# A change to a kernel

A Trainium2 kernel in raw Bass. Each change is traced through the code before it is run; then its result is given, and at the end why.

## The inputs

The reference program's inputs, by name, type and shape:

~~~text
x: float32 [64, 64, 128]
ctx_1024: float32 [64, 64, 128]
mask_Bx1x1xS2_bf1: bool [64, 1, 1, 64]
g_xattn: float32 [2]
g_ffn: float32 [2]
L0_xattn_Wq: float32 [128, 128]
L0_xattn_bq: float32 [128]
L0_xattn_Wqa: float32 [128, 16]
L0_xattn_bqa: float32 [16]
L0_xattn_Wk: float32 [128, 128]
L0_xattn_bk: float32 [128]
L0_xattn_Wka: float32 [128, 16]
L0_xattn_bka: float32 [16]
L0_xattn_Wv: float32 [128, 128]
L0_xattn_bv: float32 [128]
L0_xattn_Wt: float32 [128, 128]
L0_xattn_bt: float32 [128]
L0_xattn_Wp: float32 [128, 128]
L0_xattn_bp: float32 [128]
L0_ffn_W_router: float32 [128, 8]
L0_ffn_b_router: float32 [8]
L0_ffn_W1: float32 [8, 128, 512]
L0_ffn_b1: float32 [8, 512]
L0_ffn_W2: float32 [8, 512, 128]
L0_ffn_b2: float32 [8, 128]
L1_xattn_Wq: float32 [128, 128]
L1_xattn_Wk: float32 [128, 128]
L1_xattn_Wv: float32 [128, 128]
L1_xattn_Wo: float32 [128, 128]
L1_ffn_router_w: float32 [8, 128]
L1_ffn_w1: float32 [8, 128, 512]
L1_ffn_w2: float32 [8, 512, 128]
~~~

## The kernel

This version passes the check below. Parts that the changes do not touch are left out, as marked.

~~~python
from contextlib import ExitStack
import concourse.bass as bass
from concourse import mybir
ALU = mybir.AluOpType
ACT = mybir.ActivationFunctionType
F32 = mybir.dt.float32
F16 = mybir.dt.float16
U32 = mybir.dt.uint32
I32 = mybir.dt.int32
U8 = mybir.dt.uint8
AX = mybir.AxisListType.X
ds = bass.ds
P = 128
D = 128
SEQ = 64
NB = 64
NTOK = NB * SEQ
NT = NTOK // P
CT_TILES = 4
CHUNK = CT_TILES * P
NC = NTOK // CHUNK
# ... lines 22 to 26 left out
E, FF, TOPK = 8, 512, 2
FC = FF // P
SLOTS = NTOK * TOPK
TILE = 256
CAP = NTOK + TILE
ROW16 = 2 * D + 4
TILES = (SLOTS // TILE + E, SLOTS // TILE)
FIX0 = E * CAP
XS_ROWS = E * CAP + E * TILE
DUMMY = SLOTS
Y_ROWS = SLOTS + 2 * E * TILE
WSCALE = 256.0
# ... lines 39 to 47 left out
HEAD0 = 5
YCOLS = 1024
XS_LEAD = 8
# ... lines 51 to 54 left out
def build(nc, A, out):
    ctx = ExitStack()
    with ctx:
        def sb(name, shape, dt=F32):
            return ctx.enter_context(nc.sbuf_tensor(name, shape, dt))
        def sem(name):
            return ctx.enter_context(nc.semaphore(name))
        xs = [nc.dram_tensor(f"xs{l}", [XS_ROWS, ROW16 // 2], U32).ap() for l in range(2)]
        ys = [nc.dram_tensor(f"ys{l}", [Y_ROWS, D], F32).ap() for l in range(2)]
        qk_dram = [nc.dram_tensor(n, [NC, QK_ROWS, HG, CHUNK], F16).ap() for n in ("q_parts", "k_parts")]
        nmax_dram = nc.dram_tensor("max_rows", [2, HG, HG, HG * CHUNK], F16).ap()
        mask_dram = nc.dram_tensor("mask_row", [NT, P], F16).ap()
        X = sb("X", [P, NT, D + E])
        XN = sb("XN", [P, NT, D])
# ... lines 69 to 78 left out
        b1 = sb("b1", [P, E * FC])
        g4 = sb("g4", [P, 4])
        gt = sb("gt", [P, 4])
        ident = sb("ident", [P, P])
        ident16 = sb("ident16", [P, P], F16)
        tri16 = sb("tri16", [P, P], F16)
        ones16 = sb("ones16", [P, P], F16)
# ... lines 86 to 107 left out
        sel16 = sb("sel16", [P, NT, E], F16)
        cum16 = sb("cum16", [P, E], F16)
# ... lines 110 to 116 left out
        pack = sb("pack", [P, 2, CT_TILES, TOPK, ROW16], F16)
        turn = sb("turn", [1, XS_LEAD])
        zrow = sb("zrow", [P, ROW16], F16)
# ... lines 120 to 140 left out
        mask16 = sb("mask16", [NT, P], F16)
        mask_bias = sb("mask_bias", [P, NT])
        w1h = sb("w1h", [P, E * FF], F16)
        w1l = sb("w1l", [P, E * FF], F16)
        w2 = sb("w2", [P, E * FF])
        WORK = int(109.5 * 1024)
        work = sb("work", [P, WORK // 4])
        def at(kb, shape, dt=F32):
            size = {F32: 4, U32: 4, F16: 2}[dt]
            n = 1
            for s in shape:
                n *= s
            a = int(kb * 256)
            assert a + n * size // 4 <= WORK // 4, (kb, shape)
            v = work[:, a:a + n * size // 4]
            if dt is not F32:
                v = v.bitcast(dt)
            names = "abcdef"[:len(shape)]
            if len(shape) > 1:
                v = v.rearrange(f"p ({' '.join(names)}) -> p {' '.join(names)}",
                                **{k: s for k, s in zip(names[1:], shape[1:])})
            return v
# ... lines 163 to 170 left out
        g32 = at(68, [NB, 32])
# ... lines 172 to 178 left out
        centre = at(89.5, [D])
        crow_lg = at(82, [E])
        crow = at(83, [D])
        qb = at(83.5, [2])
        kb16 = at(84, [H])
        btq = at(102.5, [D])
        pq = at(84.25, [NB])
        pkv = at(84.5, [NB])
        smx = at(84.75, [H])
        ssum = at(84.85, [16])
        srec = at(84.95, [16])
        uT = at(85.5, [2, CHUNK])
        w1raw = at(90, [2, FF])
        padt = at(94, [E, 2, ROW16], F16)
        b2b = at(104, [E * D])
# ... lines 194 to 199 stand in the diff
        qmask = at(0, [2, HG, HG, CHUNK], F16)
        kmask = at(77.5, [2, HG, HG, CHUNK], F16)
        oTs = at(44, [2, 4 * SEQ])
        q3 = at(32, [2, HG, CHUNK], F16)
        k3 = w2[:, 0:3 * HG * CHUNK // 2].bitcast(F16).rearrange("p (u r n) -> p u r n", u=3, r=HG)
        rmaxq = at(48, [2, CT_TILES, H])
        nmax = at(48.5, [CT_TILES * H])
        nmax16 = at(48.75, [2, CT_TILES * H], F16)
        nmaxT = at(49, [P], F16)
        orec = at(49.25, [H])
        onorm = at(49.5, [H * DH])
        oT = at(50.5, [2, P])
        v9 = at(68, [2, CT_TILES, H, 2, DH + 1])
        xnT1 = at(40, [2, CHUNK])
        q16 = [w[:, 2 * s * CHUNK:2 * (s + 1) * CHUNK].rearrange("p (h n) -> p h n", h=2)
               for w, s in ((w1l, 0), (w1l, 1), (w1h, 0), (w1h, 1), (w1h, 2), (w1h, 3), (w1l, 2), (w1l, 3))]
        k16 = at(28, [NC, 2, CHUNK], F16)
        pack_more = at(4, [2, CT_TILES, TOPK, ROW16], F16)
        w1raw1 = w2[:, 3 * HG * CHUNK // 2:3 * HG * CHUNK // 2 + 2 * FF].rearrange("p (u n) -> p u n", u=2)
        pexp = XN[:, NT // 2:NT, :].rearrange("p (u t) d -> p u (t d)", u=2)
        PS = ctx.enter_context(nc.psum_tensor("PS", [P, 8, 512], F32))
# ... lines 221 to 223 left out
        w_late = sem("w_late")
# ... lines 225 to 232 left out
        c_ps, c_done = sem("c_ps"), sem("c_done")
        soft = {k: sem(f"soft_{k}") for k in ("logits", "shifted", "exp", "weights", "wT", "blocks", "pooled",
                                              "pooled_sb", "projected", "head_prod")}
        gsem = {k: sem(f"g_{k}") for k in ("moving", "ps", "sb")}
        v_ps, u_done = sem("v_ps"), sem("u_done")
        att_ps, x1_done = sem("att_ps"), sem("x1_done")
        gates = sem("gates")
        fold_in = sem("fold_in")
        rt = [{k: sem(f"r{l}_{k}") for k in ("xn", "mask", "rank", "rank_read", "ranked", "count", "packed")}
              for l in range(2)]
        table, gap, gap_exp = (sem(f"r_{k}") for k in ("table", "gap", "exp"))
        x_plus = sem("x_plus")
        scat = [[sem(f"scat{l}_{u}") for u in range((4, 2)[l])] for l in range(2)]
        tails = sem("tails")
        zero, filled = sem("zero"), sem("filled")
# ... lines 248 to 259 stand in the diff
        x_ff = [sem(f"x_ff{l}") for l in range(2)]
        xn3, x3t_ps, x3t_sb = sem("xn3"), sem("x3t_ps"), sem("x3t_sb")
        qk_ps, qk_hi, qk_lo = sem("qk_ps"), sem("qk_hi"), sem("qk_lo")
        qk_out = [sem(f"qk_out{u}") for u in range(2)]
        mask_rows, mask_T, mask_sb, mask_out = (sem(f"mask_{k}") for k in ("rows", "T", "sb", "out"))
        blank, xnT1_read = sem("blank"), sem("xnT1_read")
        ones_in = sem("ones_in")
        qk_in = [sem(f"qk_in{u}") for u in range(2)]
        qm_in = [sem(f"qm_in{u}") for u in range(2)]
        q_blank, k_blank = sem("q_blank"), sem("k_blank")
        n_out = sem("n_out")
        n_in = sem("n_in")
        v9_ps, v9_sb = sem("v9_ps"), sem("v9_sb")
        s_ps, s_max = sem("s_ps"), sem("s_max")
        n_ready, nT_ps, nT_sb = sem("n_ready"), sem("nT_ps"), sem("nT_sb")
        st_ps, p_done = sem("st_ps"), sem("p_done")
        av_ps, av_sb, head_ps, o_norm = (sem(k) for k in ("av_ps", "av_sb", "head_ps", "o_norm"))
        oT_ps, oT_sb, o_ps, x3_done = sem("oT_ps"), sem("oT_sb"), sem("o_ps"), sem("x3_done")
        stored = sem("stored")
# ... lines 279 to 281 left out
        y_spare.append(XN[:, NT - YCOLS // D:NT, :].rearrange("p t d -> p (t d)"))
        def y_slot(l, c):
# ... lines 284 to 288 left out
            return yc[:, c % 4, :, :, :], ff["xin"][c % 4], 32 * (before[1] + rounds[1] - 1) + 16 * (c // 4 + 1)
# ... lines 290 to 292 left out
        def wait(engine, s, value):
            if not (isinstance(value, int) and value == 0):
                engine.wait_ge(s, value)
        def expert_tiles(engine, l, step):
            for q in range(XS_LEAD):
                step(0, q)
            with engine.Fori(1, TILES[l] // XS_LEAD) as i:
                for q in range(XS_LEAD):
                    step(i, q)
        def tiles(c):
            return slice(c * CT_TILES, (c + 1) * CT_TILES)
        def cols(c):
            return slice(c * CHUNK, (c + 1) * CHUNK)
        def pair(p):
            return slice(2 * p * CT_TILES, (2 * p + 2) * CT_TILES)
# ... lines 308 to 325 left out
        NL = 4
        NW = 8
        ORDER = [s_.split() for s_ in (
# ... lines 329 to 331 left out
            "keys 1/values 1/scale 0/scale 1/attend 0/attend 1/key_logits 1/add 0/split 5/add 1/route 0/values 2/scale 2/"
            "values 3/scale 3/attend 2/attend 3/logits 1 1/exp 1 1/weights 1 1/choose 0/add 2/add 3/pool 1 1/pooled 1 1/"
            "rows 0/route 1/heads 1 1/values 4/scale 4/values 5/scale 5/attend 4/attend 5/choose 1/rows 1/add 4/add 5/"
            "values 6/scale 6/values 7/scale 7/attend 6/attend 7/split 6/route 2/choose 2/add 6/add 7/rows 2/split 7/"
# ... lines 336 to 374 left out
        def _(pool):
# ... lines 376 to 393 left out
            g.affine_select(out=tri16[:], in_=tri16[:], compare_op=ALU.is_gt, fill=0.0, base=0,
                            pattern=[[1, P]], channel_multiplier=-1)
            then(g.affine_select(out=hmask[:], in_=hmask[:], compare_op=ALU.is_ge, fill=0.0, base=0,
                                 pattern=[[-DH, H]], channel_multiplier=1))
            g.affine_select(out=hmask[:], in_=hmask[:], compare_op=ALU.is_ge, fill=0.0, base=DH - 1,
                            pattern=[[DH, H]], channel_multiplier=-1)
            g.iota(expert_i[:], [[CAP, E]], base=0, channel_multiplier=0)
            g.iota(rev_i[:], [[-1, E]], base=E, channel_multiplier=0)
            g.iota(id_tok[:], [[TOPK * P, NT], [1, TOPK]], base=0, channel_multiplier=TOPK)
            g.iota(id_pad[:], [[TILE, 2 * E], [P, 2]], base=DUMMY, channel_multiplier=1)
            g.iota(pos_i[:], [[P, 80]], base=0, channel_multiplier=0)
            g.iota(lane_i[:], [[1, 1]], base=0, channel_multiplier=1)
            then(g.iota(eidx_i[:, 1, 0:TILES[1]], [[1, E], [0, TILES[1] // E]], base=0, channel_multiplier=0))
            g.tensor_copy(expert_row[:], expert_i[:])
            g.tensor_copy(rev[:], rev_i[:])
            g.tensor_copy(pos128[:], pos_i[:])
# ... lines 410 to 416 stand in the diff
            pool.wait_ge(consts, 2)
            for e in range(2):
                g.dma_start(w1raw[:, e, :], A["w1_0"][e]).then_inc(w1_in[0][e], 16)
            g.dma_start(xs[0][FIX0:FIX0 + E * TILE, :].rearrange("(s u p) n -> p s u n", u=2, p=P),
                        padt.bitcast(U32)).then_inc(spare, 16)
            pool.wait_ge(spare, 16)
            g.tensor_copy(pid[:, :, :, D:D + 1], id_pad[:, 0:E, :].unsqueeze(3)).then_inc(consts, 1)
            def scatter(l, c, parts=range(CT_TILES), terms=range(TOPK)):
                pool.wait_ge(pack_lo, l * NC + c + 1)
                if 1 in terms:
                    pool.wait_ge(rt[l]["packed"], c + 1)
                pool.wait_ge(rt[l]["ranked"], group_of(l, c) + 1)
                for s in parts:
                    for k in terms:
                        T = c * CT_TILES + s
# ... lines 432 to 434 left out
            def experts(l):
                def step(i, q):
                    pool.wait_ge(ff["yrow"][q % 2], (i + before[l]) * (XS_LEAD // 2) + q // 2 + 1)
                    g.tensor_tensor(turn[:, q:q + 1], lane[0:1, :], lane[0:1, :], ALU.mult).then_inc(ff["turn"][0], 1)
                    for u in range(2):
                        g.indirect_dma_start(
                            ys[l], bass.IndirectOffsetOnAxis(xin[:, q, u, :].bitcast(U32)[:, D:D + 1], 0),
                            yrow[:, q, u, :], None).then_inc(ff["stored"][q], 16)
# ... lines 443 to 475 left out
            for q in range(HEAD0):
# ... lines 477 to 480 left out
            for q in range(HEAD0, HEAD):
                head_gathered(q)
            experts(1)
        def load_rows(sp, l, i_tile, q):
            for u in range(2):
                r = sp.value_load(rows_i[0:1, ds(i_tile * 2 + u, 1)], min_val=0, max_val=XS_ROWS - P)
                sp.dma_start(xin[:, q, u, :].bitcast(U32), xs[l][ds(r, P), :]).then_inc(ff["xin"][q], 16)
# ... lines 488 to 493 left out
        def _(sp):
            def parts_store(which, c, parts16, s_):
                for third, part in enumerate(QK_PARTS[which]):
                    rows = qk_dram[which][c, third * 32:(third + 1) * 32]
                    sp.dma_start(rows.rearrange("i r n -> (i r) n"), parts16[:, part, :]).then_inc(s_, 16)
# ... lines 499 to 510 left out
            sp.dma_start(b1[:], A["b1"]).then_inc(w_late, 16)
            sp.dma_start(b2b, A["b2"].partition_broadcast(P)).then_inc(w_late, 16)
            sp.dma_start(mask_u8[:], A["mask"]).then_inc(w_late, 16)
            sp.dma_start(w2[:].rearrange("p (e c d) -> p e c d", e=E, c=FC),
                         A["w2_0"].rearrange("e (c p) d -> p e c d", p=P)).then_inc(w_late, 16)
# ... lines 516 to 525 left out
            for e in range(E):
                r = sp.value_load(tail_i[0:1, e:e + 1], min_val=0, max_val=XS_ROWS - TILE)
                sp.dma_start(xs[0][ds(r, TILE), :].rearrange("(u p) n -> p u n", p=P), padt[:, e, :, :].bitcast(U32)).then_inc(tails, 16)
# ... lines 529 to 532 left out
            def experts(l):
                def step(i, q):
                    wait(sp, ff["stored"][q], (i + before[l]) * STORED)
                    load_rows(sp, l, i * XS_LEAD + q, q)
                for q in range(0 if l == 0 else HEAD, XS_LEAD):
                    step(0, q)
                with sp.Fori(1, rounds[l]) as i:
                    for q in range(XS_LEAD):
# ... lines 541 to 544 left out
                for q in range(XS_LEAD):
                    sp.wait_ge(ff["stored"][q], STORED * (before[l] + rounds[l]))
# ... lines 547 to 601 left out
            for c in range(NC):
# ... lines 603 to 608 left out
                elif c == 3:
# ... lines 610 to 621 left out
            sp.dma_start(w2[:].rearrange("p (e c d) -> p e c d", e=E, c=FC),
                         A["w2_1"].rearrange("e (c p) d -> p e c d", p=P)).then_inc(w2_in, 16)
# ... lines 624 to 632 left out
            sp.wait_ge(stored, 16 * NC)
        @block.tensor
        def _(pe):
            t = nc.tensor
            def mm(o, lhsT, rhs, start=True, stop=True):
                return t.matmul(o, lhsT, rhs, start=start, stop=stop, skip_group_check=True)
# ... lines 639 to 641 left out
            mm(PS[:, 4, 0:H], wqT, wa[:, 0, :])
            mm(PS[:, 4, D:2 * D], wtT, wp)
            mm(PS[:, 4, 2 * D:3 * D], wqT, wp)
            mm(PS[:, 5, 0:D], btq, wp)
            mm(PS[:, 5, 2 * D:2 * D + 2 * E], centre, wr[:].rearrange("p l e -> p (l e)"))
            mm(PS[:, 5, D:D + 1], wa32[:, 0, :, :].rearrange("p j h -> p (j h)"), bcol[:, 0:1]).then_inc(fold_ps, 1)
            def q_logits(c):
# ... lines 649 to 651 left out
                mm(PS[j:j + 32, 6 + c // 4, :], wqqa, xnT[:, cols(c)]).then_inc(soft["logits"], 1)
            def load(c):
# ... lines 654 to 656 left out
                for s in range(CT_TILES):
                    ins = t.transpose(PS[:, XT_BANK[c], s * P:(s + 1) * P], XN[:, c * CT_TILES + s, :], ident[:])
# ... lines 659 to 671 left out
            def fold_router():
                pe.wait_ge(gates, 2)
                for i, l in enumerate((0, 0, 0, 1)):
                    ins = mm(PS[:, 4, i * E:(i + 1) * E], foldT[:, i, :], wrc[:, l, :])
# ... lines 676 to 685 left out
            def pool_(r, a):
                src, w = ((XN, wq), (ctx_tok, wk))[r]
# ... lines 688 to 692 left out
                for T in range(a * NT // 2, (a + 1) * NT // 2):
                    ins = mm(PF[:, 1024 + T * 32:1024 + (T + 1) * 32], src[:, T, :],
# ... lines 695 to 697 left out
                mm(PS[:, 4 + a, :], w, xp[:, a * 512:(a + 1) * 512]).then_inc(soft["projected"], 1)
            def keys(a):
                pe.wait_ge(gsem["moving"], a + 1)
                mm(PS[:, 2 + a, :], wkT, gp.rearrange("p b h -> p (b h)")[:, a * 512:(a + 1) * 512])
                pqv = pq.rearrange("p (a j b) -> p a j b", a=2, j=4)
                for j in range(4):
                    ins = mm(PS[32 * j:32 * j + 32, a, 0:CB], wka_bk, pqv[:, a, j, :])
                ins.then_inc(gsem["ps"], 1)
            def key_logits(a):
                pe.wait_ge(gsem["sb"], a + 1)
                for b in range(a * NB // 2, (a + 1) * NB // 2):
                    c, bb = b // CB, b % CB
                    j = 32 * (c % 4)
                    ins = mm(PS[j:j + 32, 6 + a, bb * SEQ:(bb + 1) * SEQ], g32[:, b, :], ctT[:, b * SEQ:(b + 1) * SEQ])
                ins.then_inc(soft["logits"], 1)
            def values(c):
# ... lines 714 to 716 left out
                mm(PS[:, V_BANK[c], :], wv, ctT[:, cols(c)]).then_inc(v_ps, 1)
            def attended(c):
# ... lines 719 to 724 left out
                for s in range(CT_TILES):
                    o = attended_ps(c)[:, s // 2, s % 2, :]
                    T = c * CT_TILES + s
                    mm(o, uT[:, c % 2, s * P:(s + 1) * P], wtp, stop=False)
                    ins = mm(o, xnT[:, T * P:(T + 1) * P], wqp, start=False)
                ins.then_inc(att_ps, 1)
            def route_rank(l, p):
# ... lines 732 to 737 left out
                mm(o, ones16[:], bc(cum16[:], 1, n), stop=False)
                for back in range(1, n):
                    mm(o[:, back:n, :], ones16[:], sel[:, 0:n - back, :], start=False, stop=False)
                mm(o, tri16[:], sel, start=False).then_inc(rt[l]["rank"], 1)
            def route_total(l):
                pe.wait_ge(rt[l]["count"], GROUPS[l])
                mm(PS[:, BANK_RANK[l], TOTAL0:TOTAL0 + E], ones16[:], cum16[:]).then_inc(rt[l]["rank"], 1)
            def key_parts(c):
# ... lines 746 to 748 left out
                mm(PS[:, BANK_K[c % 2], :], wk1T, ctT[:, cols(c)]).then_inc(qk_ps, 1)
            for step, m, n in ORDER:
                if step == "load":
                    load(m)
                elif step == "table":
                    route_total(0)
                elif step == "keyparts":
                    key_parts(2 * m)
                    key_parts(2 * m + 1)
                elif step == "weights":
                    weights_transposed(m, n)
                elif step == "pool":
                    pool_(m, n)
                elif step == "keys":
                    keys(m)
                elif step == "key_logits":
                    key_logits(m)
                elif step == "fold":
                    (fold_transposed, fold_router)[m]()
                elif step == "choose":
                    route_rank(0, m)
                elif step == "values":
                    values(m)
                elif step == "attend":
                    attended(m)
# ... lines 774 to 781 stand in the diff
                    if l == 1 and q < HEAD and isinstance(i, int) and i == 0:
                        pe.wait_ge(head_in[q][0], head_in[q][1] + 32)
                    else:
                        pe.wait_ge(f["xin"][q], (i + i0) * 32 + (0 if l == 1 and q < HEAD else 32))
                    wait(pe, f["xT_sb"][v], m)
                    o = PS[:, v, 0:TILE].bitcast(F16).rearrange("p (h u n) -> p h u n", h=2, u=2)
                    for u in range(2):
                        for h in range(2):
                            ins = t.transpose(o[:, h, u, :], xin[:, q, u, h * D:(h + 1) * D], ident16[:])
                    ins.then_inc(f["xT"][v], 1)
                def up(i, q, e):
                    v, m = q % 2, (i + i0) * (XS_LEAD // 2) + q // 2
                    pe.wait_ge(f["xT_sb"][v], m + 1)
                    wait(pe, f["hid"][v], m)
                    for c in range(FC):
                        o = PF[:, (2 + 2 * v) * 512 + c * TILE:(2 + 2 * v) * 512 + (c + 1) * TILE]
                        for k, (w, h) in enumerate(((w1h, 0), (w1h, 1), (w1l, 0))):
# ... lines 799 to 811 stand in the diff
                def round_(i, first, last):
                    for q in range(XS_LEAD):
                        late = first and l == 1 and q == HEAD0 - 1
                        if q < XS_LEAD - 1:
                            if not late:
                                gather(i, q + 1)
                        elif not last:
                            gather(i + 1, 0)
                        up(i, q, expert(i * XS_LEAD + q))
                        if q >= 1:
                            down(i, q - 1, expert(i * XS_LEAD + q - 1))
                        elif not first:
                            down(i - 1, XS_LEAD - 1, expert(i * XS_LEAD - 1))
                        if late:
                            gather(i, q + 1)
                n = TILES[l] // XS_LEAD
# ... lines 828 to 832 left out
                down(n - 1, XS_LEAD - 1, expert(TILES[l] - 1))
# ... lines 834 to 836 left out
            def query_transposed(c):
# ... lines 838 to 840 left out
                for s in range(CT_TILES):
                    ins = t.transpose(PS[:, BANK_X3[c % 2], s * P:(s + 1) * P], XN[:, c * CT_TILES + s, :], ident[:])
                ins.then_inc(x3t_ps, 1)
            def query_projected(c):
# ... lines 845 to 847 left out
                mm(PS[:, BANK_Q[c % 2], :], wq1T, xnT1[:, c % 2, :]).then_inc(qk_ps, 1)
                for s in range(CT_TILES):
                    T = c * CT_TILES + s
                    ins = mm(PS[:, BANK_LG, T * E:(T + 1) * E], xnT1[:, c % 2, s * P:(s + 1) * P], wrc[:, 1, :])
# ... lines 852 to 860 left out
            def scores(T):
# ... lines 862 to 866 left out
                for b in range(2):
                    q_ = slice(s * P + b * SEQ, s * P + (b + 1) * SEQ)
                    for r in range(HG):
                        ins = mm(PF[b * SEQ:(b + 1) * SEQ, r * 256:(r + 1) * 256], q3[0:97, c % 2, r, q_],
                                 kmask[0:97, c % 2, :, r, q_])
                ins.then_inc(s_ps, 1)
            def scores_by_key(T):
# ... lines 874 to 879 left out
                for b in range(2):
                    q_ = slice(s * P + b * SEQ, s * P + (b + 1) * SEQ)
                    for r in range(HG):
                        ins = mm(PF[b * SEQ:(b + 1) * SEQ, 1024 + r * 256:1024 + (r + 1) * 256],
                                 k3[0:104, c % 3, r, q_], qmask[0:104, c % 2, :, r, q_])
                ins.then_inc(st_ps, 1)
            def weigh(T):
# ... lines 887 to 894 left out
                for r in range(HG):
                    for j in range(HG):
                        h = r * HG + j
                        ins = mm(WEIGHTED_PS[32 * j:32 * j + VB, r * SEQ:(r + 1) * SEQ],
# ... lines 899 to 901 left out
            def heads_by_query(T):
# ... lines 903 to 905 left out
                for r in range(HG):
                    for b in range(2):
                        o = HEADS_PS[b * SEQ:(b + 1) * SEQ, r * HG * (DH + 1):(r + 1) * HG * (DH + 1)]
                        ins = mm(o.rearrange("p (j n) -> p j n", j=HG), oTs[:, T % 2, r * SEQ:(r + 1) * SEQ],
# ... lines 910 to 917 left out
            def project_heads(T):
# ... lines 919 to 921 left out
                mm(PS[:, 6, 0:DE], oT[:, T % 2, :], wox[:]).then_inc(o_ps, 1)
            for g in range(G0, G1):
                if 0 <= g < NT:
                    if g == 0:
                        pe.wait_ge(qk_lo, 2 * NC)
                        pe.wait_ge(zero, 1)
                        mm(WEIGHTED_PS, zrow[:, 0:P], zrow[:, 0:HG * SEQ])
# ... lines 929 to 942 left out
                if k is not None:
# ... lines 944 to 947 left out
                    t.transpose(PS[:, 7, 0:P // 2].bitcast(F16), nmax16.rearrange("p k n -> p (k n)"), ident16[:])\
                        .then_inc(nT_ps, 1)
                k = chunk_at(g, -2)
                if k is not None:
                    pe.wait_ge(nT_sb, k + 1)
                    for s in range(CT_TILES):
                        T = k * CT_TILES + s
                        ins = mm(PS[:, 7, s * D:(s + 1) * D], ctT[:, T * P:(T + 1) * P], wv1T)
# ... lines 956 to 962 left out
        def _(act):
            a = nc.scalar
            act.wait_ge(w_in, 16 * NW)
            a.activation(gt[:], g4[:], ACT.Tanh).then_inc(gates, 1)
            def load(c):
                act.wait_ge(xt_ps, c + 1)
                a.activation(xnT[:, cols(c)], PS[:, XT_BANK[c], :], ACT.Copy).then_inc(xt_done, 1)
                act.wait_ge(c_ps, c + 1)
                a.activation(ctT[:, cols(c)], PS[:, CT_BANK[c], :], ACT.Copy).then_inc(c_done, 1)
            def fold_copied():
                act.wait_ge(fold_ps, 2)
                a.activation(foldT.rearrange("p i d -> p (i d)"), PS[:, 4, :], ACT.Copy).then_inc(gates, 1)
            def route_high(l, c):
# ... lines 976 to 978 left out
                a.activation(pack_of(l, c)[:, :, 0, 0:D], XN[:, slots(l, c), :], ACT.Copy).then_inc(pack_hi, 1)
            def route_copy(l, c):
                act.wait_ge(pack_lo, l * NC + c + 1)
                a.activation(pack_of(l, c)[:, :, 1, 0:2 * D], pack_of(l, c)[:, :, 0, 0:2 * D], ACT.Copy).then_inc(rt[l]["packed"], 1)
# ... lines 983 to 985 left out
            for step, m, n in ORDER:
                half = slice(n * 512, (n + 1) * 512)
                if step == "load":
                    load(m)
                elif step == "exp":
                    act.wait_ge(soft["shifted"], 2 * m + n + 1)
                    a.activation(se[:, half], sl[:, half], ACT.Exp, scale=float(DH) ** -0.5).then_inc(soft["exp"], 1)
                elif step == "pooled":
                    act.wait_ge(soft["pooled"], 2 * m + n + 1)
                    a.activation(xp[:, half], PS[:, 2 + n, :], ACT.Copy).then_inc(soft["pooled_sb"], 1)
                elif step == "keys":
                    act.wait_ge(gsem["ps"], m + 1)
                    act.wait_ge(consts, 2)
                    a.activation(g32[:, m * NB // 2:(m + 1) * NB // 2, 0:H], PS[:, 2 + m, :].rearrange("p (b h) -> p b h", h=H),
                                 ACT.Copy).then_inc(gsem["sb"], 1)
                elif step == "fold" and m == 0:
                    fold_copied()
                elif step == "keyparts":
                    for c in (2 * m, 2 * m + 1):
                        act.wait_ge(qk_ps, c + 1)
                        act.wait_ge(soft["head_prod"], 4)
                        a.activation(k16[:, c, 0, :], PS[:, BANK_K[c % 2], :], ACT.Copy).then_inc(qk_hi, 1)
                elif step == "choose":
                    route_exp(0, m)
                    for c in (2 * m, 2 * m + 1):
                        route_high(0, c)
                elif step == "rows":
                    for c in (2 * m, 2 * m + 1):
# ... lines 1014 to 1025 stand in the diff
                        for c in range(FC):
                            ins = a.activation(hid[:, v, c, :], PF[:, b * 512 + c * TILE:b * 512 + (c + 1) * TILE],
                                               ACT.Relu, bias=b1[:, ds(e * FC + c, 1)], scale=1 / WSCALE)
                    else:
# ... lines 1030 to 1035 stand in the diff
            a.activation(mask_bias[:], PS[:, 4, 0:NT], ACT.Copy).then_inc(mask_sb, 1)
            act.wait_ge(ff["stored"][XS_LEAD - 1], STORED * rounds[0])
            def blanked(m, s_):
                a.activation(m.rearrange("p j r n -> p (j r n)").rearrange("p (m n) -> p m n", n=2 * D),
                             bc(zrow[:, 0:2 * D], 1, HG * HG * CHUNK // (2 * D)), ACT.Copy).then_inc(s_, 1)
            for u in range(2):
                act.wait_ge(qk_out[u], PART_STORES * (NC // 2))
            for u in range(2):
                blanked(qmask[:, u, :, :, :], q_blank)
            for p in range(NP):
                for c in (2 * p, 2 * p + 1):
                    act.wait_ge(x3t_ps, c + 1)
                    if c >= 2:
                        act.wait_ge(xnT1_read, c - 1)
                    a.activation(xnT1[:, c % 2, :], PS[:, BANK_X3[c % 2], :], ACT.Copy).then_inc(x3t_sb, 1)
                for c in (2 * p, 2 * p + 1):
                    act.wait_ge(qk_ps, NC + c + 1)
                    a.activation(q16[c][:, 0, :], PS[:, BANK_Q[c % 2], :], ACT.Copy, scale=QK_SCALE[0])\
                        .then_inc(qk_hi, 1)
            act.wait_ge(mask_sb, 1)
            for g in range(G0, G1):
# ... lines 1057 to 1063 left out
                if 0 <= T < NT:
# ... lines 1065 to 1067 left out
                    a.activation(oTs[:, T % 2, :], WEIGHTED_PS, ACT.Copy).then_inc(av_sb, 1)
                T = g - 3
                if 0 <= T < NT:
# ... lines 1071 to 1073 left out
                    a.activation(oT[:, T % 2, :], TURNED_PS, ACT.Copy).then_inc(oT_sb, 1)
                k = chunk_at(g, 3 - LEAD)
                if k is not None:
# ... lines 1077 to 1079 left out
                    a.activation(nmaxT, PS[:, 7, 0:P // 2].bitcast(F16), ACT.Copy).then_inc(nT_sb, 1)
# ... lines 1081 to 1085 left out
                if k is not None:
# ... lines 1087 to 1090 left out
                    for hb in range(2):
                        ph = slice(hb * 64, hb * 64 + 64)
                        ins = a.activation(v9[ph, k % 2, :, :, hb, 0:DH].rearrange("p s h d -> p (s h) d"),
                                           PS[ph, 7, :].rearrange("p (n d) -> p n d", d=DH), ACT.Copy)
# ... lines 1095 to 1106 left out
            for c in range(NC):
                act.wait_ge(x_ff[1], c + 1)
                act.dma_start(out_rows[:, tiles(c), :], X[:, tiles(c), 0:D]).then_inc(stored, 16)
        @block.vector
        def _(dve):
# ... lines 1112 to 1117 left out
            def tt(o, x, y, op):
                return v_.tensor_tensor(o, x, y, op)
# ... lines 1120 to 1137 left out
            def norm_rows(t, slot, done):
                for s in range(t.stop - t.start):
                    T = t.start + s
                    ins = v_.tensor_scalar(XN[:, slot + s, :], X[:, T, 0:D], mv[:, T, 0:1], rstd[:, T:T + 1],
                                           ALU.subtract, ALU.mult)
# ... lines 1143 to 1148 left out
            def split_w1(l, raw, e):
                dve.wait_ge(w1_in[l][e % 2], 16 * (e // 2 + 1))
                o = slice(e * FF, (e + 1) * FF)
                link(v_.tensor_scalar(w1h[:, o], raw[:, e % 2, :], WSCALE, None, ALU.mult))
                v_.scalar_tensor_tensor(out=w1l[:, o], in0=raw[:, e % 2, :], scalar=WSCALE, in1=w1h[:, o],
                                        op0=ALU.mult, op1=ALU.subtract).then_inc(w1_lo[l], 1)
            def load(c):
                if c % 2:
                    return
                dve.wait_ge(x_in[c], 32)
                dve.wait_ge(x_in[c + 1], 32)
                norm(pair(c // 2), pair(c // 2).start, xn_done)
                if c == 0:
                    dve.wait_ge(w_in, 16 * NW)
                    dve.wait_ge(consts, 1)
                    v_.tensor_copy(wa32[:, :, :, 0:H], bc(wa[:], 2, 4)).then_inc(fold_in, 1)
                    v_.tensor_scalar(centre, ident[:], 1 / D, None, ALU.subtract)
# ... lines 1166 to 1171 stand in the diff
                    v_.tensor_copy(wrc[:].rearrange("p l e -> p (l e)"), PS[:, 5, 2 * D:2 * D + 2 * E])
                    v_.tensor_scalar(wka_bk, wa32[:, 1, 0, :], bcol[:, 1:2], None, ALU.mult)
                    link(tt(crow, PS[:, 5, 0:D], bpb[:], ALU.add))
                    v_.tensor_scalar(crow, crow, gt[:, 0:1], None, ALU.mult)
                    tt(qb[:, 0:1], PS[:, 5, D:D + 1], bacol[:, 0:1], ALU.add).then_inc(fold_in, 1)
            def fold_logits():
                dve.wait_ge(fold_ps, 3)
                link(v_.memset(wtp[:, DE:DEE], 0.0))
                v_.tensor_copy(wqp[:, DE:DEE], wrc[:, 0, :])
                v_.tensor_copy(wtp[:, D:DE], PS[:, 4, 0:E])
                v_.tensor_copy(wqp[:, D:DE], PS[:, 4, E:2 * E])
                v_.tensor_copy(wox[:, 0:D], wo1T)
                v_.tensor_copy(wox[:, D:DE], PS[:, 4, 3 * E:4 * E])
                v_.tensor_copy(crow_lg, PS[:, 4, 2 * E:3 * E]).then_inc(fold_in, 1)
            def shift(r, a):
                half = slice(a * 512, (a + 1) * 512)
                g3 = sl[:, half].rearrange("p (g l) -> p g l", l=SEQ)
                mx = smx[:, a * CB:(a + 1) * CB]
                if r == 0:
                    dve.wait_ge(soft["logits"], 4 * (a + 1))
                    dve.wait_ge(fold_in, 3)
                    link(v_.tensor_scalar(sl[:, half], PS[:, 6 + a, :], qb[:, 0:1], None, ALU.add))
# ... lines 1194 to 1198 left out
                tt(g3, g3, bc(mx, 2, SEQ), ALU.subtract).then_inc(soft["shifted"], 1)
            def weights(r, a):
                e3 = se[:, a * 512:(a + 1) * 512].rearrange("p (g l) -> p g l", l=SEQ)
                g_ = slice(a * CB, (a + 1) * CB)
# ... lines 1203 to 1206 left out
            def weight_blocks(r, a):
                dve.wait_ge(soft["wT"], 2 * r + a + 1)
                dve.wait_ge(consts, 2)
                for hb in range(2):
                    ph = slice(hb * 64, hb * 64 + 64)
# ... lines 1212 to 1215 left out
            def heads(r, a):
                dst, bias = ((pq, bcol[:, 0:1]), (pkv, bcol[:, 1:2]))[r]
                b_ = slice(a * NB // 2, (a + 1) * NB // 2)
# ... lines 1219 to 1255 left out
            def route_choose(l, p):
# ... lines 1257 to 1267 left out
                tt(wdif[:, t], rmax[:, 2, t], rmax[:, 0, t], ALU.subtract).then_inc(gap, 1)
# ... lines 1269 to 1285 left out
            def route_pack(l, c):
# ... lines 1287 to 1290 left out
                tt(pk[:, :, 0, D:2 * D], XN[:, slots(l, c), :], pk[:, :, 0, 0:D], ALU.subtract)\
                    .then_inc(pack_lo, 1)
            def route_weights(l, p):
# ... lines 1294 to 1297 left out
                g_ = gt[:, 2 + l:3 + l]
                v_.tensor_scalar(wgt[:, t, 0], wden[:, t], g_, None, ALU.mult)
                link(v_.scalar_tensor_tensor(out=wgt[:, t, 1], in0=wden[:, t], scalar=g_, in1=wexp[:, t], op0=ALU.mult, op1=ALU.mult))
            def route_table(l):
# ... lines 1302 to 1304 left out
                if l == 0:
                    link(v_.tensor_scalar(cnt_s[:], cnt[:], float(TILE - 1), None, ALU.add))
# ... lines 1307 to 1328 left out
                else:
# ... lines 1330 to 1334 left out
                    link(tt(alt, alt, row, ALU.subtract))
# ... lines 1336 to 1347 left out
            for step, m, a in ORDER:
                if step == "load":
                    load(m)
                elif step == "logits":
                    shift(m, a)
                elif step == "weights":
                    weights(m, a)
                elif step == "pool":
                    weight_blocks(m, a)
                elif step == "heads":
                    heads(m, a)
                elif step == "keys":
                    key_bias(m)
                elif step == "split":
                    split_w1(0, w1raw, m)
                elif step == "fold" and m == 1:
                    fold_logits()
                elif step == "table":
                    route_table(0)
                elif step == "route":
                    norm_scale(pair(m))
                elif step == "keyparts":
                    for c in (2 * m, 2 * m + 1):
                        dve.wait_ge(qk_hi, c + 1)
                        tt(k16[:, c, 1, :], PS[:, BANK_K[c % 2], :], k16[:, c, 0, :], ALU.subtract)\
                            .then_inc(qk_lo, 1)
                elif step == "choose":
# ... lines 1375 to 1377 left out
                elif step == "rows":
# ... lines 1379 to 1382 left out
                elif step == "scale":
                    scaled_values(m)
                elif step == "add":
                    residual(m)
            def parts_of_projection(c):
                dve.wait_ge(qk_hi, NC + c + 1)
                v_.scalar_tensor_tensor(out=q16[c][:, 1, :], in0=PS[:, BANK_Q[c % 2], :],
                                        scalar=QK_SCALE[0], in1=q16[c][:, 0, :],
                                        op0=ALU.mult, op1=ALU.subtract).then_inc(qk_lo, 1)
            def experts(l):
                f, i0 = ff, before[l]
                def parts(i, q):
                    v, m = q % 2, (i + i0) * (XS_LEAD // 2) + q // 2
                    dve.wait_ge(f["xT"][v], m + 1)
                    wait(dve, f["up"][v], m)
                    v_.tensor_copy(xgT[:, v, :, :].rearrange("p h n -> p (h n)"), PS[:, v, 0:TILE].bitcast(F16))\
                        .then_inc(f["xT_sb"][v], 1)
                def result(i, q):
# ... lines 1401 to 1407 stand in the diff
                        e = dve.value_load(eidx_i[0:1, l, ds(i * XS_LEAD + q, 1)], min_val=0, max_val=E - 1)
                        tt(yrow[:, q, :, :], y, bc(b2b[:, ds(e * D, D)], 1, 2), ALU.add).then_inc(f["biased"][0], 1)
                        dve.wait_ge(f["biased"][0], i * XS_LEAD + q + 1)
                        y = yrow[:, q, :, :]
                    for u in range(2):
# ... lines 1413 to 1435 stand in the diff
                if l == 0:
                    dve.wait_ge(y_sum, c + 1)
                else:
                    dve.wait_ge(s_, value)
# ... lines 1440 to 1445 stand in the diff
            v_.memset(kmask[:, 1, :, :, :], 0.0).then_inc(k_blank, 1)
            dve.wait_ge(w_late, 16 * NL)
            link(v_.tensor_copy(mask_f[:], mask_u8[:]))
            v_.tensor_scalar(mask16[:], mask_f[:], -1.0, -MASKED, ALU.add, ALU.mult)
            link(v_.tensor_scalar(mask_f[:], mask_f[:], -1.0, None, ALU.add))
            v_.tensor_scalar(mask_f[:], mask_f[:], BIG, None, ALU.mult).then_inc(mask_rows, 1)
            v_.tensor_scalar(wox[:], wox[:], gt[:, 1:2], None, ALU.mult)
            link(v_.memset(cum16[:], 0.0))
            link(v_.memset(v9, 0.0))
            for hb in range(2):
                ins = v_.memset(v9[hb * 64:hb * 64 + 64, :, :, :, hb, DH:DH + 1].rearrange("p u s h n -> p (u s h) n"), 1.0)
            ins.then_inc(blank, 1)
            for p in range(NP):
                for c in (2 * p, 2 * p + 1):
                    combine(0, c)
# ... lines 1461 to 1465 left out
            for g in range(G0, G1):
# ... lines 1467 to 1485 left out
                if 0 <= T < NT:
# ... lines 1487 to 1490 left out
                    if s == CT_TILES - 1:
# ... lines 1492 to 1498 left out
                        tt(nmax16[:, 1, :], nmax, nmax16[:, 0, :], ALU.subtract).then_inc(n_ready, 1)
                for k in route_at("norm", g):
                    dve.wait_ge(x3_done, group(1, k).stop)
                    norm_scale(group(1, k))
                    route_lg(1, k)
                for k in route_at("choose", g):
                    route_choose(1, k)
                for k in route_at("normed", g):
                    route_rows_normed(1, k)
                for k in route_at("rows", g):
                    route_rows(1, k)
                    route_weights(1, k)
                for c in route_at("pack", g):
                    route_pack(1, c)
                k = chunk_at(g, 3)
                if k == 0:
                    for c in range(NC):
                        dve.wait_ge(q_out[c], Q_STORED)
# ... lines 1517 to 1522 stand in the diff
_OUT = ((NB, SEQ, D), "float32")
def kernel(**inputs):
    import numpy as np
    import concourse.bacc as bacc
    from concourse.bass_utils import run_bass_kernel_spmd
    v = {k: np.ascontiguousarray(a) for k, a in inputs.items()}
    col = lambda a: a.reshape(D, 1)
    def by_group(a):
        z = np.zeros((4, 32), a.dtype)
        z[:, :H] = a
        return z.reshape(P, 1)
    def by_lane(w):
        return w.reshape(D, HG, HG, DH).transpose(0, 3, 2, 1).reshape(D, D)
    wo = v["L1_xattn_Wo"].T
    arrays = {
# ... lines 1538 to 1548 left out
        "b1": v["L0_ffn_b1"].reshape(E, FC, P).transpose(2, 0, 1).reshape(P, E * FC),
# ... lines 1550 to 1562 left out
~~~

## The check

Each version is built for the chip and then run in the instruction-level simulator with its race detector on. The run must end, and the outputs must be finite and agree with the reference within bounds. A version can fail by a data race, a semaphore race, a deadlock, NaN or inf, wrong values, a read of memory that it has not written, or a refusal by the build. The simulator fills memory that was never written with NaN and refuses most reads of bytes that still belong to an earlier tile.

## Change 1, to the kernel above

~~~diff
--- before.py
+++ after.py
@@ -194,6 +194,9 @@
         xin = at(0, [XS_LEAD, 2, ROW16], F16)
         xgT = at(8.25, [2, 2, TILE], F16)
         hid = at(10.25, [2, FC, TILE])
+        hid_hi = at(48, [2, FC, TILE], F16)
+        hid_lo = at(68, [2, FC, TILE], F16)
+        w2_parts = XN[:].rearrange("p t d -> p (t d)").bitcast(F16)
         yrow = at(18.5, [XS_LEAD, 2, D])
         yc = at(44, [4, CT_TILES, TOPK, D])
         fixs = at(104, [7, ROW16], F16)
@@ -248,12 +251,12 @@
         spare = sem("spare")
         fix_read, fix_kept = sem("fix_read"), sem("fix_kept")
         w1_in = [[sem(f"w1_in{l}_{u}") for u in range(2)] for l in range(2)]
-        w2_in = sem("w2_in")
+        w2_in, w2_hi, w2_lo = sem("w2_in"), sem("w2_hi"), sem("w2_lo")
         pack_hi, pack_lo = sem("pack_hi"), sem("pack_lo")
         w1_lo = [sem(f"w1_lo{l}") for l in range(2)]
         ff = {k: [sem(f"f_{k}{u}") for u in range(n)] for k, n in
               (("xin", XS_LEAD), ("xT", 2), ("xT_sb", 2), ("up", 2), ("hid", 2), ("y", 2), ("yrow", 2), ("turn", 1),
-               ("stored", XS_LEAD), ("biased", 1))}
+               ("stored", XS_LEAD), ("biased", 1), ("hi", 1), ("lo", 1))}
         rounds = [TILES[l] // XS_LEAD for l in range(2)]
         before = [0, rounds[0]]
         y_sum = sem("y_sum")
@@ -410,7 +413,7 @@
             g.tensor_copy(lane[:], lane_i[:]).then_inc(consts, 1)
             g.memset(zrow[:], 0.0).then_inc(zero, 1)
             g.memset(w2blk, 0.0)
-            g.memset(g32, 0.0)
+            g.memset(g32, 0.0).then_inc(ff["turn"][0], XS_LEAD)
             then(g.memset(padt, 0.0))
             pid = padt.bitcast(U32)
             g.tensor_copy(pid[:, :, :, D:D + 1], id_pad[:, E:2 * E, :].unsqueeze(3)).then_inc(consts, 1)
@@ -774,8 +777,6 @@
             def experts(l):
                 f, i0 = ff, before[l]
                 pe.wait_ge(w1_lo[l], E)
-                if l == 1:
-                    pe.wait_ge(w2_in, 16)
                 pe.wait_ge(table, l + 1)
                 def gather(i, q):
                     v, m = q % 2, (i + i0) * (XS_LEAD // 2) + q // 2
@@ -799,13 +800,21 @@
                             ins = mm(o, w[:, ds(e * FF + c * P, P)], xgT[:, v, h, :], start=k == 0, stop=k == 2)
                     ins.then_inc(f["up"][v], 1)
                 def down(i, q, e):
-                    v, m = q % 2, (i + i0) * (XS_LEAD // 2) + q // 2
-                    pe.wait_ge(f["hid"][v], m + 1)
+                    v, m, tile = q % 2, (i + i0) * (XS_LEAD // 2) + q // 2, (i + i0) * XS_LEAD + q
+                    if q == 0 and isinstance(i, int) and i == 0:
+                        pe.wait_ge(w2_lo, (l + 1) * E)
+                    pe.wait_ge(f["hi"][0], tile + 1)
                     wait(pe, f["yrow"][v], m)
                     for u in range(2):
+                        o = PS[:, 6 + v, u * D:(u + 1) * D]
                         for c in range(FC):
-                            ins = mm(PS[:, 6 + v, u * D:(u + 1) * D], hid[:, v, c, u * P:(u + 1) * P],
-                                     w2[:, ds(e * FF + c * D, D)], start=c == 0, stop=c == FC - 1)
+                            for part in range(2):
+                                mm(o, hid_hi[:, v, c, u * P:(u + 1) * P],
+                                   w2_parts[:, ds(e * 2 * FF + part * FF + c * D, D)], start=c + part == 0, stop=False)
+                        pe.wait_ge(f["lo"][0], 2 * tile + u + 1)
+                        for c in range(FC):
+                            ins = mm(o, hid_lo[:, v, c, u * P:(u + 1) * P],
+                                     w2_parts[:, ds(e * 2 * FF + c * D, D)], start=False, stop=c == FC - 1)
                     ins.then_inc(f["y"][v], 1)
                 def expert(tile):
                     return pe.value_load(eidx_i[0:1, l, ds(tile, 1)], min_val=0, max_val=E - 1)
@@ -1014,12 +1023,19 @@
                         route_copy(0, c)
             def experts(l):
                 f, i0 = ff, before[l]
+                act.wait_ge(w_late, 16 * NL)
+                act.wait_ge(pack_lo, (l + 1) * NC)
+                if l == 1:
+                    act.wait_ge(w2_in, 16)
+                for e in range(E):
+                    a.activation(w2_parts[:, e * 2 * FF:e * 2 * FF + FF], w2[:, e * FF:(e + 1) * FF], ACT.Copy,
+                                 scale=WSCALE).then_inc(w2_hi, 1)
                 act.wait_ge(table, l + 1)
-                act.wait_ge(w_late, 16 * NL)
                 def step(i, q):
-                    v, m = q % 2, (i + i0) * (XS_LEAD // 2) + q // 2
+                    v, m, tile = q % 2, (i + i0) * (XS_LEAD // 2) + q // 2, (i + i0) * XS_LEAD + q
                     act.wait_ge(f["up"][v], m + 1)
-                    wait(act, f["y"][v], m)
+                    if not isinstance(i, int) or tile >= 2:
+                        act.wait_ge(f["lo"][0], 2 * tile - 2)
                     b = 2 + 2 * v
                     if l == 0:
                         e = act.value_load(eidx_i[0:1, l, ds(i * XS_LEAD + q, 1)], min_val=0, max_val=E - 1)
@@ -1030,6 +1046,9 @@
                         ins = a.activation(hid[:, v, :, :].rearrange("p c n -> p (c n)"), banks(b, 1024),
                                            ACT.Gelu, scale=1 / WSCALE)
                     ins.then_inc(f["hid"][v], 1)
+                    act.wait_ge(f["hid"][v], m + 1)
+                    wait(act, f["y"][v], m)
+                    a.activation(hid_hi[:, v, :, :], hid[:, v, :, :], ACT.Copy).then_inc(f["hi"][0], 1)
                 expert_tiles(act, l, step)
             experts(0)
             act.wait_ge(mask_T, 1)
@@ -1166,6 +1185,7 @@
                     tt(btq, bcol[:, 0:1].broadcast_to([P, D]), bcol[:, 3:4].broadcast_to([P, D]), ALU.add).then_inc(fold_in, 1)
                     dve.wait_ge(fold_ps, 1)
                     dve.wait_ge(gates, 1)
+                    v_.tensor_scalar(gt[:, 2:4], gt[:, 2:4], 1 / WSCALE, None, ALU.mult)
                     v_.tensor_copy(wqqa[:, 0:H], PS[:, 4, 0:H])
                     v_.tensor_scalar(wtp[:, 0:D], PS[:, 4, D:2 * D], gt[:, 0:1], None, ALU.mult)
                     v_.tensor_scalar(wqp[:, 0:D], PS[:, 4, 2 * D:3 * D], gt[:, 0:1], None, ALU.mult)
@@ -1401,7 +1421,7 @@
                     v, m = q % 2, (i + i0) * (XS_LEAD // 2) + q // 2
                     dve.wait_ge(f["y"][v], m + 1)
                     if not (isinstance(i, int) and i + i0 == 0):
-                        dve.wait_ge(f["turn"][0], (i + i0 - 1) * XS_LEAD + q + 1)
+                        dve.wait_ge(f["turn"][0], (i + i0) * XS_LEAD + q + 1)
                         dve.wait_ge(f["stored"][q], (i + i0) * STORED)
                     y = PS[:, 6 + v, 0:2 * D].rearrange("p (u d) -> p u d", u=2)
                     if l == 0:
@@ -1413,23 +1433,46 @@
                         w = xin[:, q, u, :].bitcast(F32)[:, D + 1:D + 2]
                         ins = v_.tensor_scalar(yrow[:, q, u, :], y[:, u, :], w, None, ALU.mult)
                     ins.then_inc(f["yrow"][v], 1)
+                def low(i, q):
+                    v, m = q % 2, (i + i0) * (XS_LEAD // 2) + q // 2
+                    dve.wait_ge(f["hi"][0], (i + i0) * XS_LEAD + q + 1)
+                    wait(dve, f["y"][v], m)
+                    for u in range(2):
+                        half = slice(u * P, (u + 1) * P)
+                        tt(hid_lo[:, v, :, half], hid[:, v, :, half], hid_hi[:, v, :, half], ALU.subtract)                            .then_inc(f["lo"][0], 1)
                 def round_(i, first, last):
                     for q in range(XS_LEAD):
+                        if q >= 2:
+                            result(i, q - 2)
+                        elif not first:
+                            result(i - 1, XS_LEAD + q - 2)
+                        late = first and l == 1 and q == HEAD0 - 1
+                        if late:
+                            low(i, q - 1)
                         if q < XS_LEAD - 1:
                             parts(i, q + 1)
                         elif not last:
                             parts(i + 1, 0)
                         if q >= 1:
-                            result(i, q - 1)
+                            if not late:
+                                low(i, q - 1)
                         elif not first:
-                            result(i - 1, XS_LEAD - 1)
+                            low(i - 1, XS_LEAD - 1)
                 rounds_ = TILES[l] // XS_LEAD
                 parts(0, 0)
                 round_(0, True, False)
                 with dve.Fori(1, rounds_ - 1) as i:
                     round_(i, False, False)
                 round_(rounds_ - 1, False, True)
+                result(rounds_ - 1, XS_LEAD - 2)
+                low(rounds_ - 1, XS_LEAD - 1)
                 result(rounds_ - 1, XS_LEAD - 1)
+            def split_w2(l):
+                for e in range(E):
+                    hi, lo = (w2_parts[:, (2 * e + part) * FF:(2 * e + part + 1) * FF] for part in range(2))
+                    dve.wait_ge(w2_hi, l * E + e + 1)
+                    v_.scalar_tensor_tensor(out=lo, in0=w2[:, e * FF:(e + 1) * FF], scalar=WSCALE, in1=hi,
+                                            op0=ALU.mult, op1=ALU.subtract).then_inc(w2_lo, 1)
             def combine(l, c):
                 rows, s_, value = y_slot(l, c)
                 x = X[:, tiles(c), 0:D]
@@ -1440,6 +1483,9 @@
                     link(tt(x, x, rows[:, :, 1, :], ALU.add))
                 tt(x, x, rows[:, :, 0, :], ALU.add).then_inc(x_ff[l], 1)
             dve.wait_ge(x1_done, NC)
+            dve.wait_ge(w_late, 16 * NL)
+            split_w2(0)
+            v_.tensor_scalar(b2b, b2b, WSCALE, None, ALU.mult)
             v_.memset(kmask[:, 0, :, :, :], 0.0).then_inc(k_blank, 1)
             experts(0)
             dve.wait_ge(tails, 16 * E)
@@ -1517,6 +1563,7 @@
                 if k is not None:
                     split_w1(1, w1raw1, k)
             route_table(1)
+            split_w2(1)
             experts(1)
             for c in range(NC):
                 combine(1, c)
~~~

### Trace

1. Hunks in order.
- Allocation: `hid_hi` at 48 KiB and `hid_lo` at 68 KiB, F16 [2,4,256]; `w2_parts` is all of `XN` viewed as F16.
- Semaphores `w2_hi`, `w2_lo`, `ff["hi"]`, `ff["lo"]`.
- Pool: the `g32` memset adds 8 to `turn`.
- PE `experts`: the `w2_in` wait goes; `down` uses three fp16 products in banks 6+v.
- Act: scales `w2` into the high parts; waits on `lo` before writing `hid`; writes `hid_hi`.
- DVE: `gt[:, 2:4]` divided by WSCALE; `turn` target raised by 8; new `low`; results one tile later; `split_w2`; `b2b` scaled.

2. Sizes. `hid_hi` and `hid_lo` are each 2·4·256·2 = 4096 B: 48 to 52 KiB and 68 to 72 KiB. `xin` ends at 8.125, `xgT` at 10.25, `hid` at 18.25, `yrow` at 26.5 KiB, so there is no overlap inside the expert set. `XN` holds 32·128·4 = 16384 B, or 8192 F16. `w2_parts` needs 8·2·512 = 8192. The last slice, e=7, part=1, c=3, starts at 7168+512+384 = 8064 and ends at 8192. It fits exactly.

3. Does `w2_parts` destroy a live `XN` at layer 0? The last printed readers are Act's `route_high` and DVE's `route_pack`, which ends in `.then_inc(pack_lo, 1)`. Act waits `pack_lo >= (l + 1) * NC`, that is 8. PE's older reads through `pool_` fed products that Act has already copied under `soft["pooled"]`. At layer 1 the wait is 16. `pexp` shares the upper half of `XN`; Act writes it and PE's `weigh` reads it. Act copies `WEIGHTED_PS` to `oTs` for every T before `experts(1)`; the wait before that copy is in left-out lines, but such a copy needs the finished product. No printed line reads the old contents afterwards.

4. After `experts(0)` `XN` is reused by `y_spare` and by norms. SP waits every `stored[q]` at its full count. Stored needs `yrow`, `yrow` needs `y`, and `y` follows the last PE read of `w2_parts`. DVE norms come after its own last `result`, which waits `y`. Both orders hold.

5. `hid_hi` lies in `yc` (44 to 60 KiB) and over `rmaxq`, `nmax16`, `nmaxT`, `oT`. The `yc` loads follow the full stored counts. At layer 1 the first `hid_hi` write needs `up`, which PE issues after all attention products, and `up` needs `xT_sb` from DVE after its attention work. `hid_lo` over `g32` and `v9` is written after `hi`, hence after PE's `key_logits` or `weigh`. The `v9` memset after `experts(0)` follows the final `result`, so the last `hid_lo` read is over.

6. `w2` itself. Layer 0: Act waits `w_late >= 16 * NL`, and so does DVE. Layer 1: Act waits `w2_in >= 16`; DVE reads `w2` only after `w2_hi >= 8 + e + 1`, which inherits that order. `hi` is written by Act before DVE's `lo`. PE's first `down(0, 0, ...)`, traced at q=1 with i the integer 0, waits `w2_lo >= (l+1)*8`. The removed PE wait therefore has a replacement before its first use.

7. Tile hand-offs, tile t. Act writes `hid` after `lo >= 2t-2`: tile t-2 gives its second increment at 2(t-2)+2 = 2t-2, exact. For t=0,1 it is skipped; in layer 1 the base is 40, so t=40 waits 78, which is tiles 0 to 38. Act then waits `hid[v] >= m+1` before reading its own output, and `y[v] >= m` before replacing `hid_hi`. DVE `low` waits `hi >= t+1` and `y[v] >= m` before replacing `hid_lo`. PE waits `lo >= 2t+1`, then `2t+2`, for the two halves. The two increments per tile match.

8. Is there a cycle? PE trip q: gather(q+1), up(q), down(q-1). DVE trip q: result(q-2), parts(q+1), low(q-1). Result(q-2) needs down(q-2), issued on PE's preceding trip, whose `lo` DVE gave on its preceding trip. Parts(q+1) needs gather(q+1) and up(q-1). Down(q-1) needs hi(q-1), lo(q-1) and result(q-3). All point backwards or to independent work. First trips: q=0 parts(1); q=1 parts(2), low(0); q=2 result(0), parts(3), low(1). End: result(6), low(7), result(7), so down(7) gets `lo`; its bank was already drained by result(5) in the last round's q=7.

9. Layer 1's late gather at q=4: PE runs up(4), down(3), gather(5). DVE with `late` runs result(2), low(3), parts(5). Parts(5) before low(3) would have closed a cycle; the printed branch puts `low` first, and its second call is suppressed by `if not late`.

10. `turn` now. In the first dynamic trip i=1, `result(i - 1, 6)` evaluates round 0 with a register. The old target would be -8+7 = -1; the new one is 7, met by the memset's 8. Its `stored` target is 0. For i=2, q=0 round 1 asks 9, which is 8 plus Pool's first step: the same condition as before. Layer 1, round 0, q=0 asks 41 = 8 + 33, the Pool step for slot 0 of round 4. Increments all come from Pool. The Trainium skill lists compute increments by 1 but shows no refusal of a larger one; this remains a small doubt.

11. PSUM groups. For each u, only c=0, part=0 has start, and the final low product has stop. u=0 is complete, `lo` products included, before u=1 starts in the same bank. The Trainium skill's PSUM page says start clears bits, not data, so u=0's result stays. DVE reads after `y`, and PE rewrites after `yrow[v] >= m`. Banks 0–1, 2–5 and 6–7 remain distinct.

12. Scale. Products give 256·y. Layer 0 adds 256·b2 from `b2b`, then multiplies by a gate over 256; layer 1 has no bias and uses gt[:, 3]/256. `gt[:, 2:4]` is scaled after `gates >= 1`, once, well before `route_weights`. The gate columns 0 and 1 stay untouched. Dropping only low·low leaves an error near 2^-22, close to fp32. The `b2b` write carries no increment, but the first `xT_sb` follows it on DVE, PE waits on that, and DVE's `result` waits on PE's `y`; this closes the read.

13. Legality: DVE's new `tt` and `scalar_tensor_tensor` read SBUF tiles on all 128 partitions, so their start quadrants agree. Act writes F16 to SBUF only. PE takes F16 on both sides.

14. Weighing: no fault is found. The riskiest new access is Act's overwrite of `XN` by `w2_parts`, closed by `act.wait_ge(pack_lo, (l + 1) * NC)`. Remaining doubt sits with hidden `XN` readers and the increment of 8. The forecast is a pass.

Verdict before the run: it passes the check (chance of passing: 80 in 100).

### Result

The version passed the check. It also gave the right result on a Trainium2 chip.

## Why change 1 passed

A near version deadlocked:

~~~text
DeadlockException: Deadlock detected!
simulate(): machine quiescent with 22 timeline(s) still parked — deadlock:
  Core 0: PE waits for DVE, DVE waits for PE.
  The program has branches, so an instruction said to be still to come may never run.
  Core 0: PE is stuck at I-9174 (Matmult, kernel.py:641): f_lo0 (Sem210) is 43 and must be >= 44. DVE I-16526 (TensorTensor, kernel.py:1138) would add 1, but comes 3 instructions aft
~~~

From that version to this one (the hunks that bear on the fault; 2 others are left out):

~~~diff
--- before.py
+++ after.py
@@ -807,12 +807,12 @@
                     wait(pe, f["yrow"][v], m)
                     for u in range(2):
+                        o = PS[:, 6 + v, u * D:(u + 1) * D]
                         for c in range(FC):
                             for part in range(2):
-                                mm(PS[:, 6 + v, u * D:(u + 1) * D], hid_hi[:, v, c, u * P:(u + 1) * P],
+                                mm(o, hid_hi[:, v, c, u * P:(u + 1) * P],
                                    w2_parts[:, ds(e * 2 * FF + part * FF + c * D, D)], start=c + part == 0, stop=False)
-                    pe.wait_ge(f["lo"][0], tile + 1)
-                    for u in range(2):
+                        pe.wait_ge(f["lo"][0], 2 * tile + u + 1)
                         for c in range(FC):
-                            ins = mm(PS[:, 6 + v, u * D:(u + 1) * D], hid_lo[:, v, c, u * P:(u + 1) * P],
+                            ins = mm(o, hid_lo[:, v, c, u * P:(u + 1) * P],
                                      w2_parts[:, ds(e * 2 * FF + c * D, D)], start=False, stop=c == FC - 1)
                     ins.then_inc(f["y"][v], 1)
@@ -1445,4 +1447,7 @@
                         elif not first:
                             result(i - 1, XS_LEAD + q - 2)
+                        late = first and l == 1 and q == HEAD0 - 1
+                        if late:
+                            low(i, q - 1)
                         if q < XS_LEAD - 1:
                             parts(i, q + 1)
@@ -1450,5 +1455,6 @@
                             parts(i + 1, 0)
                         if q >= 1:
-                            low(i, q - 1)
+                            if not late:
+                                low(i, q - 1)
                         elif not first:
                             low(i - 1, XS_LEAD - 1)
~~~

The easiest break is the one trip where PE gathers late. `TILES` is (40, 32), so layer 1 starts at tile 40. In its first round, at q = 4 (`HEAD0 - 1`), PE runs `up` for slot 4, `down` for slot 3, and only then `gather(i, q + 1)` for slot 5.

In the near version DVE ran `parts(i, q + 1)` for slot 5 before `low(i, q - 1)` for slot 3. `parts` waits on `xT`, which that late gather increments. PE's `down` for slot 3 waited `tile + 1` = 43 + 1 = 44, and the message shows `f_lo0` at 43. The missing increment is a DVE `TensorTensor` "3 instructions" behind, which is likely the `low` subtract. Each engine waited for the other.

The passing version sets `late` on DVE, calls `low(i, q - 1)` before `parts`, and suppresses the second call with `if not late`. The deciding rule comes from the code: each engine issues in its written order, so the `low` that `down` needs must precede the `parts` that needs the gather after `down`.

The near version also started u = 1 before the low products of u = 0 in the same bank. By the Trainium skill's PSUM page, that start clears the bits of u = 0, so its first low product overwrites the sum of the high products. The deadlock report does not show this. The passing loop finishes u = 0 first.

The trace in hindsight. The forecast was right. Step 9 decided it: it names `parts` for slot 5 before `low` for slot 3 as the cycle, and the near run bears that out. Step 11 closes the bank-clearing hazard.

Step 10 is false in "For i=2, q=0 round 1 asks 9": `result(i, q - 2)` asks 9 in trip i = 1, at loop q = 2; trip i = 2 asks 15 and 16 of round 1. The balance of `turn` still holds.

Step 3 rested on left-out lines for `weigh`, and hidden `XN` readers stayed open. The pass, with the right result on the chip, settles the doubt about the increment of 8 and shows no harm from hidden readers in those runs.

To carry over. When a pipeline stage gains a hand-off between two engines, replay both issue orders for every special-cased trip, here the late gather, and check that each increment is issued before its engine waits on work the peer issues only afterwards. Where accumulation groups share a PSUM bank and quadrant, also check that one is complete before the next one's start.
